# A change to a kernel

A Trainium2 kernel in raw Bass. Each change is traced through the code before it is run; then its result is given, and at the end why.

## The kernel

This version passes the check below. Parts that the changes do not touch are left out, as marked.

~~~python
from contextlib import ExitStack
import concourse.bass as bass
from concourse import mybir
ALU = mybir.AluOpType
ACT = mybir.ActivationFunctionType
AX = mybir.AxisListType
F32 = mybir.dt.float32
BF16 = mybir.dt.bfloat16
U32 = mybir.dt.uint32
P = 128
CREDIT = 4
class Flag:
# ... lines 13 to 16 left out
    def value(self, place, at):
        part, k = place
# ... lines 19 to 26 left out
def but(n, flag):
    return flag, n
class Queue:
# ... lines 30 to 34 left out
    def wait(self, *flags):
        part = self.program.part
        for f in flags:
            f, back = f if isinstance(f, tuple) else (f, 0)
            self.items[part].append(("wait", f, (part, f.count[part] - back)))
    def do(self, fn, signal=None, apart=False):
        part = self.program.part
        if apart and self.items[part] and self.items[part][-1][0] == "wait":
            self.items[part].append(("hold", None, None))
        self.items[part].append(("do", fn, signal))
        if signal is not None:
            signal.count[part] += 1
# ... lines 47 to 63 left out
        self.part = "prologue"
# ... lines 65 to 78 left out
        for _ in short:
            pass
def build_block_stack(nc, d):
    BATCH, SEQ, D = d["x"].shape
    KD = D // P
    GT = 4
    G = GT * P
    GROUPS = SEQ // G
    HEADS, HD = 16, 16
    WINDOW = 128
    FF = d["mlp_w1T"].shape[1]
    KF = FF // P
    ED = d["out_wT"].shape[0]
    KE = ED // P
    NS = d["A_log"].shape[1]
    RANK = d["dt_wT"].shape[0]
    TAPS = d["conv_w"].shape[1]
    EXPERTS, _, MFF = d["W1"].shape
    KM = MFF // P
    EPS = 1e-5
    MASKED = -1e30
    QSCALE = float(HD) ** -0.5
    PAIRS = HEADS // 2
# ... lines 102 to 107 stand in the diff
        def sb(name, shape, dt=F32):
            return ctx.enter_context(nc.sbuf_tensor(name, shape, dt))
        def flag(name, step=1):
            f = Flag(nc, ctx, name, step)
# ... lines 112 to 114 left out
        banks = [ctx.enter_context(nc.psum_tensor(f"bank{i}", [P, 512], F32)) for i in range(8)]
        filled = [flag(f"filled{i}") for i in range(8)]
        drained = [flag(f"drained{i}") for i in range(8)]
        w_qkv = sb("w_qkv", [P, KD, 3 * D])
        w_o = sb("w_o", [P, KD, D])
        w_1 = sb("w_1", [P, KD, FF])
        w_2 = sb("w_2", [P, KF, D])
        w_r = sb("w_r", [P, KD, D])
        w_k = sb("w_k", [P, KD, D])
        w_v = sb("w_v", [P, KD, D])
        w_in = sb("w_in", [P, KD, 2 * ED])
        w_x = sb("w_x", [P, KE, RANK + 2 * NS])
# ... lines 127 to 133 left out
        a_neg = sb("a_neg", [P, KE, NS])
        b2_rows = sb("b2_rows", [P, D])
        ident = sb("ident", [P, P])
# ... lines 137 to 140 left out
        power = sb("power", [P, GT])
        spare = sb("spare", [P, 4])
        col = {}
        at_col = 0
        for name, n in (("ln1_g", KD), ("ln1_b", KD), ("ln2_g", KD), ("ln2_b", KD), ("mlp_b1", KF),
                        ("mu_r", KD), ("mu_k", KD), ("dt_b", KE), ("D", KE),
                        ("even", 1), ("odd", 1)):
            col[name] = vecs[:, at_col:at_col + n]
            at_col += n
        assert at_col <= 64
        x_in = sb("x_in", [P, GT, D])
        y = sb("y", [P, GT, D])
        z = sb("z", [P, GT, D])
        x1 = sb("x1", [P, GROUPS, GT, D])
        stats = sb("stats", [P, GT, 6])
        mean_var = sb("mean_var", [P, GT, 2])
        rstd = sb("rstd", [P, GT])
# ... lines 158 to 173 stand in the diff
        xp_tail = sb("xp_tail", [P, KE, TAPS - 1])
        zs = sb("zs", [P, KE, G])
        xc = sb("xc", [P, KE, G])
        dbc = sb("dbc", [RANK + 2 * NS, G])
        delta = sb("delta", [P, KE, G])
        u = sb("u", [P, KE, G])
        state = sb("state", [P, NS, KE])
        region_s = sb("region_s", [P, 4 * KE * H])
        bx = region_s[:, 0:2 * KE * H].rearrange("p (r e t) -> p r e t", r=2, e=KE)
# ... lines 183 to 188 stand in the diff
        mean = sb("mean", [P, KD])
        scores = sb("scores", [1, 8])
        top = sb("top", [1, 8])
        top_i = sb("top_i", [1, 8], U32)
        e_b1 = sb("e_b1", [P, KM])
        e_b2 = sb("e_b2", [1, D])
        c_dram = nc.dram_tensor("c_rows_dram", (NS, G), F32, kind="Internal").ap()
# ... lines 196 to 201 left out
        x_landed = flag("x_landed", 16)
        c_stored = flag("c_stored", 16)
        c_landed = [flag(f"c_landed{i}", 16) for i in range(2)]
        w_picked = flag("w_picked", 16)
# ... lines 206 to 217 stand in the diff
        x_view = d["x"].rearrange("b (g t p) c -> (b g) p t c", g=GROUPS, p=P)
        out_view = d["out"].rearrange("b (g t p) c -> (b g) p t c", g=GROUPS, p=P)
        def flat(ap):
            return ap.rearrange("p t c -> p (t c)")
        def normalize(src, dst, ready, free=()):
            dve.wait(ready, f["ln_stats"], f["ln_rstd"])
            for t in range(GT):
                dve.do(lambda e, at, t=t: e.bn_stats(stats[:, t, :], src[:, t, :]),
                       signal=f["ln_stats"] if t == GT - 1 else None)
            dve.wait(f["ln_stats"])
            for t in range(GT):
                dve.do(lambda e, at, t=t: e.bn_aggr(mean_var[:, t, :], stats[:, t, :]), apart=True,
                       signal=f["ln_stats"] if t == GT - 1 else None)
            pool.wait(f["ln_stats"], f["ln_out"])
            pool.do(lambda e, at: e.tensor_scalar(rstd[:, :], mean_var[:, :, 1], EPS, None, ALU.add),
                    apart=True, signal=f["ln_rstd"])
            pool.wait(f["ln_rstd"])
            pool.do(lambda e, at: e.tensor_tensor(rstd[:, :], rstd[:, :], power[:, :], ALU.pow),
                    signal=f["ln_rstd"])
            dve.wait(f["ln_rstd"], *filled[0:4], *free)
            for t in range(GT):
                dve.do(lambda e, at, t=t: e.tensor_scalar(
                    dst[:, t, :], src[:, t, :], mean_var[:, t, 0:1], rstd[:, t:t + 1],
                    ALU.subtract, ALU.mult), signal=f["ln_out"] if t == GT - 1 else None)
        def transposed(src, pair, evacuate):
            pe.wait(f["ln_out"])
            for c in range(KD):
                bank = pair[c]
                pe.wait(drained[bank])
                for t in range(GT):
                    pe.do(lambda e, at, t=t, c=c, bank=bank: e.transpose(
                        banks[bank][:, t * P:(t + 1) * P], src[:, t, c * P:(c + 1) * P], ident[:, :]),
                        signal=filled[bank] if t == GT - 1 else None)
            for c in range(KD):
                act.wait(filled[pair[c]])
                act.do(evacuate(c, banks[pair[c]]), signal=drained[pair[c]])
        def product_T(bank, lhsT, rhs, parts, rows=P):
            pe.wait(drained[bank])
            for i in range(parts):
# ... lines 257 to 262 stand in the diff
                t = 2 * n + j
                for i in range(parts):
                    pe.do(lambda e, at, i=i, j=j, t=t: e.matmul(
                        banks[bank][:, j * D:(j + 1) * D], srcT(i, slice(t * P, (t + 1) * P)), weight(i),
                        start=(i == 0), stop=(i == parts - 1 and bias is None)),
                        signal=filled[bank] if (j == 1 and i == parts - 1 and bias is None) else None)
                if bias is not None:
                    pe.do(lambda e, at, j=j: e.matmul(
                        banks[bank][:, j * D:(j + 1) * D], ones_row[:, :], bias, start=False, stop=True),
# ... lines 272 to 278 stand in the diff
            yield 6
            normalize(y, z, f["ln_out"], [f["x2_ready"]])
            yield 6
# ... lines 282 to 295 stand in the diff
                bank = (2, 3, 0, 1)[m]
                product_T(bank, lambda i, m=m: w_qkv[:, i, m * P:(m + 1) * P],
                          lambda i: nT[:, i, 1:1 + G], KD)
                if m < KD:
                    act.wait(filled[bank], f["mix_used"], f["moe_used"])
                    for par, keep in enumerate(("even", "odd")):
                        act.do(lambda e, at, m=m, bank=bank, par=par, keep=keep: e.activation(
                            q_par[:, par, m, :], banks[bank][:, :], ACT.Copy, scale=col[keep]),
                            signal=drained[bank] if par else None)
                else:
                    dve.wait(filled[bank], f["carry_in"])
                    dve.do(lambda e, at, m=m, bank=bank: e.tensor_copy(
                        kT[:, m - KD, WINDOW:WINDOW + G], banks[bank][:, :]), signal=drained[bank])
                yield 1
            for n in range(GT // 2):
                bank = 2 + n
# ... lines 312 to 330 stand in the diff
                k, q = divmod(p, 4)
                rows = slice(32 * q, 32 * q + 32)
                mask = band_first if (g == 0 and c == 0) else band
                pe.wait(drained[bank])
# ... lines 335 to 337 left out
                for par in range(2):
                    pe.do(lambda e, at, par=par: e.matmul(
                        banks[bank][:, 256 * par:256 * par + 256],
                        q_par[rows, par, k, c * P:(c + 1) * P], kT[rows, k, c * P:(c + 2) * P],
                        start=False, stop=(par == 1), skip_group_check=True),
                        signal=filled[bank] if par == 1 else None)
                dve.wait(filled[bank])
# ... lines 345 to 409 stand in the diff
                dve.wait(filled[bank], f["ln_out"])
                dve.do(lambda e, at, n=n, bank=bank: e.tensor_tensor(
                    tiles(y, n), banks[bank][:, :], tiles(y, n), ALU.add), signal=drained[bank])
            yield 3
            dve.wait(drained[0], drained[1])
            pool.wait(drained[0], drained[1], f["x3_ready"])
            pool.do(lambda e, at: e.tensor_tensor(x1[:, g, :, :], x_in[:, :, :], y[:, :, :], ALU.add),
                    signal=f["base_sum"])
            if prefetch is not None:
                sp.wait(f["base_sum"])
                sp.do(lambda e, at: e.dma_start(
                    x_in[:, :, :], x_view[bass.ds(at["round"] * GROUPS + prefetch, 1)].rearrange(
                        "o p t c -> (o p) t c")), signal=x_landed)
            pool.wait(f["base_sum"])
            pool.do(lambda e, at: e.tensor_tensor(
                x1[:, g, :, :], x1[:, g, :, :],
                b2_rows[:, :].rearrange("p (o c) -> p o c", o=1).broadcast_to([P, GT, D]), ALU.add),
                signal=f["base_ready"])
            normalize(y, z, drained[1])
            yield 8
            transposed(z, (0, 1), lambda c, bank: lambda e, at: e.activation(
                nT[:, c, 1:1 + G], bank[:, :], ACT.Identity, bias=col["ln2_b"][:, c:c + 1],
                scale=col["ln2_g"][:, c:c + 1]))
            yield 4
            pe.wait(drained[0], drained[1], w_back)
            for m in range(KF):
# ... lines 436 to 442 stand in the diff
                if m % 4 == 3:
                    yield 4
            pe.wait(*drained[0:4])
            for n in range(GT // 2):
                bank = n
                product_rows(bank, n, lambda i, t: hT[:, i, t], lambda i: w_2[:, i, :], KF)
                dve.wait(filled[bank], f["base_ready"])
                dve.do(lambda e, at, n=n, bank=bank: e.tensor_tensor(
# ... lines 451 to 457 stand in the diff
                dve.do(lambda e, at: e.memset(nT[:, :, 0:1], 0.0), signal=f["front_zero"])
            else:
                dve.do(lambda e, at: e.tensor_copy(nT[:, :, 0:1], last_n[:, :, :]), signal=f["front_zero"])
            yield 7
            transposed(z, (0, 1), lambda c, bank: lambda e, at: e.activation(
                nT[:, c, 1:1 + G], bank[:, :], ACT.Copy))
            pool.wait(drained[0], drained[1], f["front_zero"], f["mlp_used"])
            pool.do(lambda e, at: e.tensor_tensor(diff, nT[:, :, 1:1 + G], nT[:, :, 0:G], ALU.subtract),
                    signal=f["diff_ready"])
            dve.wait(f["diff_ready"], f["mlp_used"])
            if g == 0:
                dve.do(lambda e, at: e.tensor_copy(last_n[:, :, :], nT[:, :, G:G + 1]))
            for a, mu in ((1, "mu_k"), (0, "mu_r")):
                for k in range(KD):
                    dve.do(lambda e, at, a=a, mu=mu, k=k: e.scalar_tensor_tensor(
                        out=mixT[:, a, k, :], in0=diff[:, k, :], scalar=col[mu][:, k:k + 1],
                        in1=nT[:, k, 0:G], op0=ALU.mult, op1=ALU.add), signal=f["mix_ready"])
            yield 8
            pe.wait(but(2, f["mix_ready"]))
            for m in range(KD):
                bank = 2 + m
                product_T(bank, lambda i, m=m: w_k[:, i, m * P:(m + 1) * P],
                          lambda i: mixT[:, 1, i, :], KD)
                act.wait(filled[bank])
                act.do(lambda e, at, m=m, bank=bank: e.activation(
                    aT[:, m, :], banks[bank][:, :], ACT.Relu), signal=drained[bank])
                pool.wait(drained[bank])
                pool.do(lambda e, at, m=m: e.tensor_tensor(aT[:, m, :], aT[:, m, :], aT[:, m, :], ALU.mult),
                        signal=f["k_sq"])
            yield 2
            pe.wait(f["mix_ready"])
            for n in range(GT // 2):
                bank = n
                product_rows(bank, n, lambda i, t: mixT[:, 0, i, t], lambda i: w_r[:, i, :], KD)
# ... lines 492 to 498 stand in the diff
                bank = 2 + n
                product_rows(bank, n, lambda i, t: aT[:, i, t], lambda i: w_v[:, i, :], KD)
                dve.wait(filled[bank], drained[0], drained[1])
                dve.do(lambda e, at, n=n, bank=bank: e.scalar_tensor_tensor(
                    out=tiles(z, n), in0=tiles(z, n), scalar=1.0, in1=banks[bank][:, :],
                    op0=ALU.add, op1=ALU.mult), signal=drained[bank])
            for n in range(GT // 2):
                dve.wait(drained[2 + n])
# ... lines 507 to 513 stand in the diff
            transposed(z, (0, 1), lambda c, bank: lambda e, at: e.activation(
                nT[:, c, 1:1 + G], bank[:, :], ACT.Copy))
            dve.wait(f["xp_used"], f["hc_used"], f["tail_ready"], f["hc_ready"])
            if g == 0:
# ... lines 518 to 522 left out
            for m in range(KE):
                bank = 2 + m
                product_T(bank, lambda i, m=m: w_in[:, i, m * P:(m + 1) * P],
                          lambda i: nT[:, i, 1:1 + G], KD)
                dve.wait(filled[bank], f["hc_ready"])
                dve.do(lambda e, at, m=m, bank=bank: e.tensor_copy(
                    xpT[:, m, TAPS - 1:TAPS - 1 + G], banks[bank][:, :]), signal=drained[bank])
            for m in range(KE):
                bank = (6, 7, 0, 1)[m]
                product_T(bank, lambda i, m=m: w_in[:, i, ED + m * P:ED + (m + 1) * P],
                          lambda i: nT[:, i, 1:1 + G], KD)
                act.wait(filled[bank], f["yg_ready"])
                act.do(lambda e, at, m=m, bank=bank: e.activation(
                    zs[:, m, :], banks[bank][:, :], ACT.Silu), signal=drained[bank])
            for m in range(KE):
                bank = 2 + m
                pe.wait(f["xp_ready"], drained[bank])
                product_T(bank, lambda i, m=m: conv_diag[:, m, i, :],
                          lambda i, m=m: xpT[:, m, i:i + G], TAPS)
# ... lines 542 to 548 stand in the diff
                        apart=True, signal=f["tail_ready"])
            pe.wait(drained[2], drained[3], drained[4], drained[5])
            product_T(6, lambda i: w_x[:, i, :], lambda i: xc[:, i, :], KE, rows=RANK + 2 * NS)
            act.wait(filled[6], c_stored)
            act.do(lambda e, at: e.activation(dbc[:, :], banks[6][0:RANK + 2 * NS, :], ACT.Copy),
                   signal=drained[6])
            sp.wait(drained[6], *c_landed)
            sp.do(lambda e, at: e.dma_start(c_dram, dbc[RANK + NS:RANK + 2 * NS, :]), signal=c_stored)
            sp.wait(c_stored)
            load_c(0)
            pe.wait(drained[6])
            for m in range(KE):
                bank = 2 + m
                product_T(bank, lambda i, m=m: w_dt[:, m * P:(m + 1) * P], lambda i: dbc[0:RANK, :], 1)
                dve.wait(filled[bank], f["yg_used"])
                dve.do(lambda e, at, m=m, bank=bank: e.tensor_scalar(
                    delta[:, m, :], banks[bank][:, :], col["dt_b"][:, m:m + 1], 40.0, ALU.add, ALU.min),
# ... lines 566 to 569 left out
            for m in range(KE):
                act.do(lambda e, at, m=m: e.activation(delta[:, m, :], delta[:, m, :], ACT.Ln, bias=1.0),
                       signal=f["sp_ln"])
            for m in range(KE):
                bank = 2 + m
                dve.wait(but(KE - 1 - m, f["sp_ln"]))
                dve.do(lambda e, at, m=m, bank=bank: e.scalar_tensor_tensor(
                    out=delta[:, m, :], in0=banks[bank][:, :], scalar=col["dt_b"][:, m:m + 1],
                    in1=delta[:, m, :], op0=ALU.add, op1=ALU.max), signal=drained[bank])
            for m in range(KE):
                dve.wait(drained[2 + m])
                dve.do(lambda e, at, m=m: e.tensor_tensor(
                    u[:, m, :], delta[:, m, :], xc[:, m, :], ALU.mult), signal=f["u_ready"])
        def load_c(block):
            half, n0 = divmod(block, NS // CB)
            sp.wait(f["hc_ready"])
            sp.do(lambda e, at: e.dma_start(
                c_rows[:, block % 2, :, :],
# ... lines 588 to 669 stand in the diff
                bank = n
                product_rows(bank, n, lambda i, t: delta[:, i, t], lambda i: w_out[:, i, :], KE)
                dve.wait(filled[bank], out_stored)
# ... lines 673 to 679 stand in the diff
            act.wait(f["mean_sum"])
            transposed(z, (2, 3), lambda c, bank: lambda e, at: e.activation(
                y4T[:, c, g * G:(g + 1) * G], bank[:, :], ACT.Copy, accum_out=sums[:, g, c:c + 1]))
        def route():
            dve.wait(drained[2], drained[3])
            dve.do(lambda e, at: e.tensor_tensor(mean[:, :], sums[:, 0, :], sums[:, 1, :], ALU.add),
                   signal=f["mean_sum"])
            dve.wait(f["mean_sum"])
            dve.do(lambda e, at: e.tensor_scalar(mean[:, :], mean[:, :], 1.0 / SEQ, None, ALU.mult),
                   signal=f["mean_ready"])
            pe.wait(f["mean_ready"], drained[0])
            for k in range(KD):
                pe.do(lambda e, at, k=k: e.matmul(banks[0][0:1, 0:EXPERTS], mean[:, k:k + 1],
                                                  w_route[:, k, :], start=(k == 0), stop=False))
            pe.do(lambda e, at: e.matmul(banks[0][0:1, 0:EXPERTS], ones_row[:, 0:1], b_route[:, :],
                                         start=False, stop=True), signal=filled[0])
            dve.wait(filled[0], f["pick_ready"])
# ... lines 697 to 702 left out
            sp.wait(f["pick_ready"], f["mlp_used"], f["moe_used"])
# ... lines 704 to 714 left out
        def expert(more):
            pe.wait(w_picked, *drained)
            for g in range(GROUPS):
                for m in range(KM):
                    bank = 2 + m % 6
                    product_T(bank, lambda i, m=m: w_1[:, i, m * P:(m + 1) * P],
                              lambda i, g=g: y4T[:, i, g * G:(g + 1) * G], KD)
                    act.wait(filled[bank], f["moe_used"], w_picked, f["mix_used"])
                    act.do(lambda e, at, m=m, bank=bank: e.activation(
                        hT[:, m, :], banks[bank][:, :], ACT.Relu, bias=e_b1[:, m:m + 1]),
                        signal=drained[bank])
                pe.wait(*drained)
                for n in range(GT // 2):
                    bank = n
                    product_rows(bank, n, lambda i, t: hT[:, i, t], lambda i: w_2[:, i, :], KM,
                                 bias=e_b2[:, :])
                    dve.wait(filled[bank], f["x3_ready"])
# ... lines 732 to 738 stand in the diff
                    x3[:, g, :, :]), signal=out_stored)
            if more:
                sp.wait(f["moe_used"])
                for dst, src in MLP_WEIGHTS:
# ... lines 743 to 747 left out
        def alone(stream):
            for _ in stream:
                pass
        pg.part = "prologue"
# ... lines 752 to 754 left out
        for part, last in (("body", False), ("epilogue", True)):
            pg.part = part
# ... lines 757 to 798 left out
        def _(e):
# ... lines 800 to 803 left out
            constants(e)
            run(e, sp)
            e.wait_ge(out_stored.sem, out_stored.step * (CREDIT + BATCH * GROUPS))
        @block.gpsimd
# ... lines 808 to 814 stand in the diff
            e.memset(kT[:, :, :], 0.0).then_inc(s_chain, 1)
            e.wait_ge(s_chain, 3)
            e.affine_select(out=ident[:, :], in_=ident[:, :], compare_op=ALU.not_equal, fill=1.0, base=0,
                            pattern=[[-1, P]], channel_multiplier=1).then_inc(s_chain, 1)
# ... lines 819 to 823 left out
            e.tensor_copy(ident_bf[:, :], ident[:, :])
# ... lines 825 to 830 left out
        def _(e):
            e.memset(col["even"], 0.0).then_inc(s_dve, 1)
# ... lines 833 to 838 left out
            e.tensor_scalar(col["odd"], col["even"], -1.0, QSCALE, ALU.mult, ALU.add).then_inc(s_dve, 1)
# ... lines 840 to 849 left out
        def _(e):
            e.wait_ge(s_w, 16 * len(WEIGHTS))
            e.activation(a_neg[:, :, :], a_neg[:, :, :], ACT.Exp).then_inc(s_act, 1)
            e.wait_ge(s_act, 1)
            e.activation(a_neg[:, :, :], a_neg[:, :, :], ACT.Copy, scale=-1.0).then_inc(s_act, 1)
# ... lines 855 to 857 left out
        def _(e):
# ... lines 859 to 897 left out
~~~

## The check

Each version is built for the chip and then run in the instruction-level simulator with its race detector on. The run must end, and the outputs must be finite and agree with the reference within bounds. A version can fail by a data race, a semaphore race, a deadlock, NaN or inf, wrong values, a read of memory that it has not written, or a refusal by the build. The simulator fills memory that was never written with NaN and refuses most reads of bytes that still belong to an earlier tile.

## Change 1, to the kernel above

~~~diff
--- before.py
+++ after.py
@@ -102,6 +102,7 @@
     H = G // 2
     CB = 4
     RING, LAG = 4, 2
+    ATT = 2.2
     FRONT_US, SCAN_US = 150.0, 96.0
     assert WINDOW == P and SEQ % G == 0 and HD == 16
     with ExitStack() as ctx:
@@ -158,16 +159,15 @@
         nT = sb("nT", [P, KD, 1 + G])
         last_n = sb("last_n", [P, KD, 1])
         kT = sb("kT", [P, KD, WINDOW + G])
-        v_pad = sb("v_pad", [P, 1 + GT, PAIRS, 2, 2, HD])
+        v_rows = sb("v_rows", [P, 1 + GT, D])
         neg_max = sb("neg_max", [P, HEADS])
-        den = sb("den", [P, HEADS])
+        den = sb("den", [P, 2, HEADS])
         rden = sb("rden", [P, HEADS])
         aT = sb("aT", [P, KD, G])
         probT = sb("probT", [P, 2, 2, 2 * P])
-        region_f = sb("region_f", [P, 5120])
+        region_f = sb("region_f", [P, KF * G])
         q_par = region_f[:, 0:4 * G].rearrange("p (a k t) -> p a k t", a=2, k=KD)
         prob = region_f[:, 4 * G:4 * G + 2048].rearrange("p (r a k) -> p r a k", r=RING, a=2)
-        dgs = region_f[:, 4 * G + 2048:4 * G + 3072].rearrange("p (r a k) -> p r a k", r=RING, a=2)
         hT = region_f[:, 0:KF * G].rearrange("p (f t) -> p f t", t=G)
         mixT = region_f[:, 0:4 * G].rearrange("p (a k t) -> p a k t", a=2, k=KD)
         diff = region_f[:, 4 * G:6 * G].rearrange("p (k t) -> p k t", k=KD)
@@ -183,6 +183,7 @@
         hc = region_s[:, 2 * KE * H:4 * KE * H].rearrange("p (r e t) -> p r e t", r=2, e=KE)
         xpT = region_s[:, 0:KE * (TAPS - 1 + G)].rearrange("p (e t) -> p e t", e=KE)
         c_rows = sb("c_rows", [P, 2, CB, H])
+        decay = sb("decay", [P, RING, 2, H])
         x3 = sb("x3", [P, GROUPS, GT, D])
         y4T = sb("y4T", [P, KD, SEQ])
         sums = sb("sums", [P, GROUPS, KD])
@@ -206,12 +207,12 @@
         w_back = flag("w_back", 16)
         out_stored = flag("out_stored", 16)
         f = {n: flag(n) for n in (
-            "ln_stats", "ln_rstd", "ln_out", "carry_in", "q_ready", "kv_ready", "keys_used",
-            "neg_max_ready", "rden_ready", "diag_ready", "turned", "probT_ready", "probT_used",
+            "ln_stats", "ln_rstd", "ln_out", "carry_in", "keys_used",
+            "neg_max_ready", "rden_ready", "probT_used",
             "aT_ready", "y1_ready", "base_sum", "base_ready", "mlp_used", "x1_ready",
             "last_ready", "front_zero", "diff_ready", "mix_ready", "mix_used", "k_sq", "gated", "x2_ready",
             "xp_ready", "xp_used", "tail_ready", "xc_ready", "sp_in", "sp_exp", "sp_ln", "u_ready",
-            "bx_ready", "h_ready", "hc_ready", "hc_used", "state_ready", "yd_ready", "yg_ready", "yg_used",
+            "bx_ready", "decay_ready", "h_ready", "hc_ready", "hc_used", "state_ready", "yd_ready", "yg_ready", "yg_used",
             "x3_ready", "mean_sum", "mean_ready", "max_ready", "pick_ready", "moe_used", "out_ready")}
         pg = Program([ctx.enter_context(nc.semaphore(f"held{n}")) for n in range(5)])
         pe, act, dve, pool, sp = pg.pe, pg.act, pg.dve, pg.pool, pg.sp
@@ -257,6 +258,9 @@
                 pe.do(lambda e, at, i=i: e.matmul(banks[bank][0:rows, :], lhsT(i), rhs(i),
                                                   start=(i == 0), stop=(i == parts - 1)),
                       signal=filled[bank] if i == parts - 1 else None)
+        def products_done(done):
+            pe.wait(*filled)
+            pe.do(lambda e, at: e.nop(), signal=done)
         def product_rows(bank, n, srcT, weight, parts, bias=None):
             pe.wait(drained[bank])
             for j in range(2):
@@ -272,7 +276,7 @@
                         signal=filled[bank] if j == 1 else None)
         def tiles(t, n):
             return flat(t[:, 2 * n:2 * n + 2, :])
-        ROWS_B, DECAY, Y = 4, 5, (6, 7)
+        ROWS_B, Y = (4, 5), (6, 7)
         def front(s, g, prefetch):
             normalize(x_in, y, x_landed, [f["base_ready"]])
             dve.wait(f["ln_out"])
@@ -282,14 +286,13 @@
             transposed(z, (0, 1), lambda c, bank: lambda e, at: e.activation(
                 nT[:, c, 1:1 + G], bank[:, :], ACT.Identity, bias=col["ln1_b"][:, c:c + 1],
                 scale=col["ln1_g"][:, c:c + 1]))
-            pool.wait(f["keys_used"], f["kv_ready"])
+            pool.wait(f["keys_used"], drained[3])
             if g == 0:
                 pool.do(lambda e, at: e.memset(kT[:, :, 0:WINDOW], 0.0), apart=True)
-                pool.do(lambda e, at: e.memset(v_pad[:, 0, :, :, :, :], 0.0), signal=f["carry_in"])
+                pool.do(lambda e, at: e.memset(v_rows[:, 0, :], 0.0), signal=f["carry_in"])
             else:
                 pool.do(lambda e, at: e.tensor_copy(kT[:, :, 0:WINDOW], kT[:, :, G:G + WINDOW]), apart=True)
-                pool.do(lambda e, at: e.tensor_copy(v_pad[:, 0, :, :, :, :], v_pad[:, GT, :, :, :, :]),
-                        signal=f["carry_in"])
+                pool.do(lambda e, at: e.tensor_copy(v_rows[:, 0, :], v_rows[:, GT, :]), signal=f["carry_in"])
             yield 4
             pe.wait(drained[0], drained[1])
             for m in range(2 * KD):
@@ -312,19 +315,11 @@
                 product_rows(bank, n, lambda i, t: nT[:, i, 1 + t.start:1 + t.stop],
                              lambda i: w_qkv[:, i, 2 * D:3 * D], KD)
                 dve.wait(filled[bank], f["carry_in"])
-                for j in range(2):
-                    for par in range(2):
-                        dve.do(lambda e, at, n=n, j=j, par=par, bank=bank: e.tensor_copy(
-                            v_pad[:, 1 + 2 * n + j, :, par, par, :],
-                            banks[bank][:, j * D:(j + 1) * D].rearrange(
-                                "p (a b d) -> p a b d", b=2, d=HD)[:, :, par, :]),
-                            signal=(drained[bank] if n < GT // 2 - 1 else f["kv_ready"])
-                            if (j == 1 and par == 1) else None)
+                dve.do(lambda e, at, n=n, bank=bank: e.tensor_copy(
+                    flat(v_rows[:, 1 + 2 * n:3 + 2 * n, :]), banks[bank][:, :]), signal=drained[bank])
                 yield 1.5
-            dve.wait(f["kv_ready"])
-            dve.do(lambda e, at: e.memset(spare[:, 0:1], 0.0), signal=drained[3])
             work = [(c, p) for c in range(GT) for p in range(PAIRS)]
-            pe.wait(f["kv_ready"], drained[0], drained[1], drained[2], drained[3])
+            pe.wait(*drained[0:4])
             def scores_of(n):
                 c, p = work[n]
                 bank, r = n % 2, n % RING
@@ -345,65 +340,73 @@
                 dve.do(lambda e, at: e.tensor_reduce(
                     neg_max[:, 2 * p:2 * p + 2], banks[bank][:, :].rearrange("p (a k) -> p a k", a=2),
                     AX.X, ALU.max, negate=True), signal=f["neg_max_ready"])
-                act.wait(f["neg_max_ready"], but(RING - LAG - 1, drained[2]))
+                act.wait(f["neg_max_ready"], but(RING - LAG, filled[2]))
                 for par in range(2):
                     h = 2 * p + par
                     act.do(lambda e, at, par=par, h=h: e.activation(
                         prob[:, r, par, :], banks[bank][:, 256 * par:256 * par + 256], ACT.Exp,
-                        bias=neg_max[:, h:h + 1], accum_out=den[:, h:h + 1]),
+                        bias=neg_max[:, h:h + 1], accum_out=den[:, c % 2, h:h + 1]),
                         signal=drained[bank] if par else None)
-                dve.wait(drained[bank])
-                dve.do(lambda e, at: e.reciprocal(rden[:, 2 * p:2 * p + 2], den[:, 2 * p:2 * p + 2]),
-                       signal=f["rden_ready"])
-                pool.wait(f["rden_ready"], but(RING - LAG - 1, drained[2]))
-                pool.do(lambda e, at: e.tensor_tensor(
-                    dgs[:, r, :, :],
-                    ident[:, :].rearrange("p (o k) -> p o k", o=1).broadcast_to([P, 2, P]),
-                    rden[:, 2 * p:2 * p + 2].rearrange("p (a o) -> p a o", o=1).broadcast_to([P, 2, P]),
-                    ALU.mult), signal=f["diag_ready"])
-            def turn(n, ahead):
+            def turn(n):
                 bank, r = 2, n % RING
-                pe.wait(drained[bank], but(ahead, f["diag_ready"]))
+                pe.wait(drained[bank], drained[n % 2])
                 for par in range(2):
                     for half in range(2):
-                        pe.do(lambda e, at, par=par, half=half: e.matmul(
+                        pe.do(lambda e, at, par=par, half=half: e.transpose(
                             banks[bank][:, (2 * par + half) * P:(2 * par + half + 1) * P],
-                            prob[:, r, par, half * P:(half + 1) * P], dgs[:, r, par, :],
-                            start=True, stop=True), signal=filled[bank] if par and half else None)
-                act.wait(filled[bank], but(1, f["probT_used"]) if n else f["probT_used"])
+                            prob[:, r, par, half * P:(half + 1) * P], ident[:, :]),
+                            signal=filled[bank] if par and half else None)
+                act.wait(filled[bank], f["probT_used"])
                 act.do(lambda e, at: e.activation(
                     flat(probT[:, n % 2, :, :]), banks[bank][:, :], ACT.Copy), signal=drained[bank])
             def values_of(n):
                 c, p = work[n]
                 bank = 3
-                k, q = divmod(p, 4)
                 if p == 0:
                     pe.wait(drained[bank])
                 pe.wait(drained[2])
                 for i, (par, half) in enumerate(((0, 0), (0, 1), (1, 0), (1, 1))):
+                    h = 2 * p + par
                     last = filled[bank] if p == PAIRS - 1 else f["probT_used"]
-                    pe.do(lambda e, at, i=i, par=par, half=half: e.matmul(
-                        banks[bank][32 * q:32 * q + 32, k * P:(k + 1) * P],
-                        v_pad[:, c + half, p, par, :, :].rearrange("p b d -> p (b d)"),
+                    pe.do(lambda e, at, par=par, half=half, h=h: e.matmul(
+                        banks[bank][:, h * HD:(h + 1) * HD],
                         probT[:, n % 2, par, half * P:(half + 1) * P],
-                        start=(i == 0), stop=(i == 3)), signal=last if i == 3 else None)
+                        v_rows[:, c + half, h * HD:(h + 1) * HD],
+                        start=(half == 0), stop=(half == 1)), signal=last if i == 3 else None)
                 if p == PAIRS - 1:
-                    act.wait(filled[bank], f["k_sq"])
-                    act.do(lambda e, at: e.activation(
-                        aT[:, :, c * P:(c + 1) * P],
-                        banks[bank][:, 0:KD * P].rearrange("p (k t) -> p k t", k=KD), ACT.Copy),
-                        signal=drained[bank])
-                    pe.wait(drained[bank])
-                    pe.do(lambda e, at: e.nop(), signal=f["probT_used"])
-            for n in range(len(work) + LAG + 1):
+                    products_done(f["probT_used"])
+                    dve.wait(filled[bank], filled[2])
+                    dve.do(lambda e, at: e.reciprocal(rden[:, :], den[:, c % 2, :]), signal=f["rden_ready"])
+                    dve.wait(f["rden_ready"])
+                    dve.do(lambda e, at: e.tensor_tensor(
+                        z[:, c % 2, :].rearrange("p (h k) -> p h k", k=HD),
+                        banks[bank][:, 0:D].rearrange("p (h k) -> p h k", k=HD),
+                        rden[:, :].rearrange("p (h o) -> p h o", o=1).broadcast_to([P, HEADS, HD]),
+                        ALU.mult), signal=drained[bank])
+            def turn_out(c):
+                bank = 2
+                pe.wait(drained[bank], drained[3])
+                for k in range(KD):
+                    pe.do(lambda e, at, k=k: e.transpose(
+                        banks[bank][:, k * P:(k + 1) * P], z[:, c % 2, k * P:(k + 1) * P], ident[:, :]),
+                        signal=filled[bank] if k == KD - 1 else None)
+                act.wait(filled[bank], f["k_sq"])
+                act.do(lambda e, at: e.activation(
+                    aT[:, :, c * P:(c + 1) * P],
+                    banks[bank][:, 0:KD * P].rearrange("p (k t) -> p k t", k=KD), ACT.Copy),
+                    signal=drained[bank])
+            for n in range(len(work) + LAG + 2):
+                if LAG + 1 <= n <= len(work) + LAG:
+                    values_of(n - LAG - 1)
+                if n > LAG + 1 and (n - LAG - 1) % PAIRS == 0:
+                    turn_out((n - LAG - 1) // PAIRS - 1)
+                if LAG <= n < len(work) + LAG:
+                    turn(n - LAG)
                 if n < len(work):
                     scores_of(n)
-                if LAG <= n < len(work) + LAG:
-                    turn(n - LAG, min(LAG, len(work) - 1 - (n - LAG)))
-                if n >= LAG + 1:
-                    values_of(n - LAG - 1)
-                yield 2.2
-            pe.do(lambda e, at: e.nop(), signal=f["keys_used"])
+                yield ATT
+            products_done(f["keys_used"])
+            pe.wait(drained[2])
             for n in range(GT // 2):
                 bank = n
                 product_rows(bank, n, lambda i, t: aT[:, i, t], lambda i: w_o[:, i, :], KD)
@@ -436,7 +439,7 @@
                 bank = (2, 3, 0, 1)[m % 4]
                 product_T(bank, lambda i, m=m: w_1[:, i, m * P:(m + 1) * P],
                           lambda i: nT[:, i, 1:1 + G], KD)
-                act.wait(filled[bank], f["keys_used"], f["diag_ready"])
+                act.wait(filled[bank], f["keys_used"])
                 act.do(lambda e, at, m=m, bank=bank: e.activation(
                     hT[:, m, :], banks[bank][:, :], ACT.Gelu, bias=col["mlp_b1"][:, m:m + 1]),
                     signal=drained[bank])
@@ -451,7 +454,7 @@
                     tiles(x1[:, g, :, :], n), banks[bank][:, :], tiles(x1[:, g, :, :], n), ALU.add),
                     signal=drained[bank])
                 yield 3.5
-            pe.do(lambda e, at: e.nop(), signal=f["mlp_used"])
+            products_done(f["mlp_used"])
             normalize(x1[:, g, :, :], z, drained[1])
             dve.wait(f["diff_ready"], f["mix_ready"])
             if g == 0:
@@ -492,7 +495,7 @@
                 act.wait(filled[bank])
                 act.do(lambda e, at, n=n, bank=bank: e.activation(
                     tiles(z, n), banks[bank][:, :], ACT.Tanh, scale=0.5), signal=drained[bank])
-            pe.do(lambda e, at: e.nop(), signal=f["mix_used"])
+            products_done(f["mix_used"])
             yield 2
             pe.wait(f["k_sq"])
             for n in range(GT // 2):
@@ -507,7 +510,7 @@
                 dve.do(lambda e, at, n=n: e.scalar_tensor_tensor(
                     out=tiles(x1[:, g, :, :], n), in0=tiles(z, n), scalar=0.5,
                     in1=tiles(x1[:, g, :, :], n), op0=ALU.mult, op1=ALU.add), signal=f["x2_ready"])
-            pe.do(lambda e, at: e.nop(), signal=f["keys_used"])
+            products_done(f["keys_used"])
             yield 3
         def middle(g):
             normalize(x1[:, g, :, :], z, f["x2_ready"])
@@ -542,7 +545,7 @@
                 act.wait(filled[bank])
                 act.do(lambda e, at, m=m, bank=bank: e.activation(
                     xc[:, m, :], banks[bank][:, :], ACT.Silu), signal=drained[bank])
-            pe.do(lambda e, at: e.nop(), signal=f["xp_used"])
+            products_done(f["xp_used"])
             if g == 0:
                 pool.wait(f["xp_used"])
                 pool.do(lambda e, at: e.tensor_copy(xp_tail[:, :, :], xpT[:, :, G:G + TAPS - 1]),
@@ -588,82 +591,110 @@
                 c_dram[n0 * CB:(n0 + 1) * CB, half * H:(half + 1) * H].rearrange(
                     "(o n) t -> o n t", o=1).broadcast_to([P, CB, H])), signal=c_landed[block % 2])
         def scan(g):
-            steps = [(half, n) for half in range(2) for n in range(NS)]
+            steps = [(half, n, part) for half in range(2) for n in range(NS) for part in range(2)]
+            def place(k):
+                half, n, part = steps[k]
+                return half, n, part, slice(2 * part, 2 * part + 2), slice(half * H, (half + 1) * H)
             def rows_b(i):
-                half, n = steps[i]
+                half, n, _, _, ts = place(2 * i)
+                bank = ROWS_B[i % 2]
                 sel = ident[RANK:RANK + 2 * NS, RANK + n:RANK + n + 1].broadcast_to([2 * NS, P])
-                pe.wait(drained[ROWS_B])
-                pe.do(lambda e, at: e.matmul(banks[ROWS_B][:, 0:H], sel,
-                                             dbc[RANK:RANK + 2 * NS, half * H:(half + 1) * H],
-                                             start=True, stop=True), signal=filled[ROWS_B])
-            def times_b(i, part, behind):
-                half, n = steps[i]
-                es = slice(2 * part, 2 * part + 2)
-                dve.wait(filled[ROWS_B], f["u_ready"], but(behind, f["hc_ready"]), but(1, f["state_ready"]),
-                         f["xp_used"], f["tail_ready"])
+                pe.wait(drained[bank])
+                pe.do(lambda e, at: e.matmul(banks[bank][:, 0:H], sel, dbc[RANK:RANK + 2 * NS, ts],
+                                             start=True, stop=True), signal=filled[bank])
+            def states_behind(k):
+                return 0 if k < 2 or (g == GROUPS - 1 and k >= NS * 2) else 1
+            def times_b(k):
+                half, n, part, es, ts = place(k)
+                bank = ROWS_B[k // 2 % 2]
+                dve.wait(filled[bank], f["u_ready"], but(2 if k > 1 else 0, f["hc_ready"]),
+                         but(states_behind(k), f["state_ready"]), f["xp_used"], f["tail_ready"])
                 dve.do(lambda e, at: e.tensor_tensor(
-                    bx[:, i % 2, es, :], u[:, es, half * H:(half + 1) * H],
-                    banks[ROWS_B][:, 0:H].rearrange("p (o t) -> p o t", o=1).broadcast_to([P, 2, H]),
-                    ALU.mult), signal=drained[ROWS_B] if part else f["bx_ready"])
+                    bx[:, k // 2 % 2, es, :], u[:, es, ts],
+                    banks[bank][:, 0:H].rearrange("p (o t) -> p o t", o=1).broadcast_to([P, 2, H]),
+                    ALU.mult), signal=drained[bank] if part else f["bx_ready"])
+            def decays(k):
+                half, n, part, es, ts = place(k)
+                act.wait(f["u_ready"], but(1 if k > 3 else 0, f["h_ready"]))
+                for j in range(2):
+                    act.do(lambda e, at, j=j: e.activation(
+                        decay[:, k % RING, j, :], delta[:, 2 * part + j, ts], ACT.Exp,
+                        scale=a_neg[:, 2 * part + j, n:n + 1]), signal=f["decay_ready"] if j else None)
+            def run_h(k):
+                half, n, part, es, ts = place(k)
+                first = g == 0 and half == 0
+                dve.wait(but(min(2, len(steps) - 1 - k), f["decay_ready"]), but(states_behind(k), f["state_ready"]))
+                if part == 0 or k == len(steps) - 1:
+                    dve.wait(f["bx_ready"], drained[ROWS_B[0]], drained[ROWS_B[1]])
+                for j in range(2):
+                    m = 2 * part + j
+                    dve.do(lambda e, at, j=j, m=m: e.tensor_tensor_scan(
+                        bx[:, k // 2 % 2, m, :], decay[:, k % RING, j, :], bx[:, k // 2 % 2, m, :],
+                        0.0 if first else state[:, n, m:m + 1], ALU.mult, ALU.add),
+                        signal=f["h_ready"] if j else None)
+            def times_c(k):
+                half, n, part, es, ts = place(k)
+                i = k // 2
+                pool.wait(f["h_ready"], but(2, f["hc_used"]), c_landed[i // CB % 2])
+                pool.do(lambda e, at: e.tensor_tensor(
+                    hc[:, i % 2, es, :], bx[:, i % 2, es, :],
+                    c_rows[:, (i // CB) % 2, i % CB:i % CB + 1, :].broadcast_to([P, 2, H]), ALU.mult),
+                    signal=f["hc_ready"])
+            def keep_state(k):
+                half, n, part, es, ts = place(k)
+                if not (g == GROUPS - 1 and half == 1):
+                    act.wait(f["h_ready"])
+                    act.do(lambda e, at: e.activation(
+                        state[:, n, es], bx[:, k // 2 % 2, es, H - 1], ACT.Copy), signal=f["state_ready"])
+            def sum_n(k):
+                half, n, part, es, ts = place(k)
+                bank = Y[part]
+                if n == 0:
+                    pe.wait(drained[bank])
+                pe.wait(f["hc_ready"])
+                pe.do(lambda e, at: e.matmul(
+                    banks[bank][:, :], ident[:, :], flat(hc[:, k // 2 % 2, es, :]),
+                    start=(n == 0), stop=(n == NS - 1)),
+                    signal=filled[bank] if n == NS - 1 else f["hc_used"])
+                if n == NS - 1:
+                    products_done(f["hc_used"])
+            def gate(half):
+                ts = slice(half * H, (half + 1) * H)
+                for m in range(KE):
+                    bank, j = Y[m // 2], m % 2
+                    dve.wait(filled[bank])
+                    dve.do(lambda e, at, m=m, bank=bank, j=j: e.scalar_tensor_tensor(
+                        out=xc[:, m, ts], in0=xc[:, m, ts], scalar=col["D"][:, m:m + 1],
+                        in1=banks[bank][:, j * H:(j + 1) * H], op0=ALU.mult, op1=ALU.add),
+                        signal=drained[bank] if j else None)
+                dve.wait(drained[Y[0]], drained[Y[1]], f["decay_ready"])
+                dve.do(lambda e, at: e.tensor_tensor(
+                    delta[:, :, ts], xc[:, :, ts], zs[:, :, ts], ALU.mult), signal=f["yg_ready"])
             pe.wait(drained[6])
-            rows_b(0)
-            times_b(0, 0, 0)
-            times_b(0, 1, 0)
-            rows_b(1)
-            for i, (half, n) in enumerate(steps):
-                if i % CB == 0 and i // CB + 1 < 2 * NS // CB:
-                    load_c(i // CB + 1)
-                for part in range(2):
-                    es = slice(2 * part, 2 * part + 2)
-                    act.wait(drained[DECAY], f["u_ready"])
-                    for j in range(2):
-                        act.do(lambda e, at, j=j, half=half, n=n, part=part: e.activation(
-                            banks[DECAY][:, j * H:(j + 1) * H],
-                            delta[:, 2 * part + j, half * H:(half + 1) * H], ACT.Exp,
-                            scale=a_neg[:, 2 * part + j, n:n + 1]), signal=filled[DECAY] if j else None)
-                    dve.wait(filled[DECAY], drained[ROWS_B] if i == 0 else but(0, f["bx_ready"]))
-                    for j in range(2):
-                        m = 2 * part + j
-                        first = g == 0 and half == 0
-                        dve.do(lambda e, at, j=j, m=m, n=n, i=i, first=first: e.tensor_tensor_scan(
-                            bx[:, i % 2, m, :], banks[DECAY][:, j * H:(j + 1) * H], bx[:, i % 2, m, :],
-                            0.0 if first else state[:, n, m:m + 1], ALU.mult, ALU.add),
-                            signal=drained[DECAY] if j else None)
-                    pool.wait(drained[DECAY], but(3, f["hc_used"]), c_landed[i // CB % 2])
-                    pool.do(lambda e, at, i=i, es=es: e.tensor_tensor(
-                        hc[:, i % 2, es, :], bx[:, i % 2, es, :],
-                        c_rows[:, (i // CB) % 2, i % CB:i % CB + 1, :].broadcast_to([P, 2, H]), ALU.mult),
-                        signal=f["hc_ready"])
-                    if n == 0:
-                        pe.wait(drained[Y[part]])
-                    pe.wait(f["hc_ready"])
-                    pe.do(lambda e, at, i=i, es=es, n=n, part=part: e.matmul(
-                        banks[Y[part]][:, :], ident[:, :], flat(hc[:, i % 2, es, :]),
-                        start=(n == 0), stop=(n == NS - 1)),
-                        signal=filled[Y[part]] if n == NS - 1 else f["hc_used"])
-                    if n == NS - 1:
-                        pe.do(lambda e, at: e.nop(), signal=f["hc_used"])
-                    if not (g == 1 and half == 1):
-                        act.wait(drained[DECAY])
-                        act.do(lambda e, at, i=i, n=n, es=es: e.activation(
-                            state[:, n, es], bx[:, i % 2, es, H - 1], ACT.Copy), signal=f["state_ready"])
-                    if i + 1 < len(steps):
-                        times_b(i + 1, part, 2)
-                        if part and i + 2 < len(steps):
-                            rows_b(i + 2)
-                if n == NS - 1:
-                    for m in range(KE):
-                        bank, j = Y[m // 2], m % 2
-                        dve.wait(filled[bank])
-                        dve.do(lambda e, at, m=m, bank=bank, j=j, half=half: e.scalar_tensor_tensor(
-                            out=xc[:, m, half * H:(half + 1) * H], in0=xc[:, m, half * H:(half + 1) * H],
-                            scalar=col["D"][:, m:m + 1], in1=banks[bank][:, j * H:(j + 1) * H],
-                            op0=ALU.mult, op1=ALU.add), signal=drained[bank] if j else None)
-                    dve.wait(drained[Y[0]], drained[Y[1]], filled[DECAY])
-                    dve.do(lambda e, at, half=half: e.tensor_tensor(
-                        delta[:, :, half * H:(half + 1) * H], xc[:, :, half * H:(half + 1) * H],
-                        zs[:, :, half * H:(half + 1) * H], ALU.mult), signal=f["yg_ready"])
-                yield 3.0
+            for i in range(2):
+                rows_b(i)
+            for k in range(2):
+                decays(k)
+            times_b(0)
+            for k in range(len(steps) + 1):
+                if k < len(steps):
+                    if k % (2 * CB) == 0 and k // (2 * CB) + 1 < 2 * NS // CB:
+                        load_c(k // (2 * CB) + 1)
+                    if k + 2 < len(steps):
+                        decays(k + 2)
+                    if k + 1 < len(steps):
+                        times_b(k + 1)
+                    run_h(k)
+                if k:
+                    sum_n(k - 1)
+                    keep_state(k - 1)
+                if k < len(steps):
+                    times_c(k)
+                    if k % 2 == 0 and k and k // 2 + 1 < 2 * NS:
+                        rows_b(k // 2 + 1)
+                if k and k % (2 * NS) == 0:
+                    gate(k // (2 * NS) - 1)
+                yield 1.5
         def back(g):
             pe.wait(f["yg_ready"])
             for n in range(GT // 2):
@@ -673,7 +704,7 @@
                 dve.do(lambda e, at, n=n, bank=bank: e.tensor_tensor(
                     tiles(x3[:, g, :, :], n), banks[bank][:, :], tiles(x1[:, g, :, :], n), ALU.add),
                     signal=drained[bank])
-            pe.do(lambda e, at: e.nop(), signal=f["yg_used"])
+            products_done(f["yg_used"])
             dve.wait(drained[0], drained[1])
             dve.do(lambda e, at: e.memset(spare[:, 2:3], 0.0), signal=f["x3_ready"])
             normalize(x3[:, g, :, :], z, f["x3_ready"])
@@ -732,7 +763,7 @@
                     dve.do(lambda e, at, g=g, n=n, bank=bank: e.tensor_tensor(
                         tiles(x3[:, g, :, :], n), banks[bank][:, :], tiles(x3[:, g, :, :], n), ALU.add),
                         signal=drained[bank])
-                pe.do(lambda e, at: e.nop(), signal=f["moe_used"])
+                products_done(f["moe_used"])
                 sp.wait(drained[0], drained[1])
                 sp.do(lambda e, at, g=g: e.dma_start(
                     out_view[bass.ds(at["round"] * GROUPS + g, 1)].rearrange("o p t c -> (o p) t c"),
@@ -808,7 +839,7 @@
         def _(e):
             e.memset(ident[:, :], 0.0).then_inc(s_chain, 1)
             e.memset(band[:, :, :, :], 0.0).then_inc(s_chain, 1)
-            e.memset(v_pad[:, :, :, :, :, :], 0.0)
+            e.memset(v_rows[:, :, :], 0.0)
             e.memset(spare[:, :], 0.0)
             e.memset(ones_row[:, :], 1.0)
             e.memset(power[:, :], -0.5)
~~~

### Trace

**Step 1. The diff, hunk by hunk.**
- 102: `ATT = 2.2`, a yield weight.
- 158: `v_pad` becomes `v_rows [P,1+GT,D]`; `den` gets two halves; `region_f` shrinks to `KF*G`; `dgs` goes.
- 183: new SBUF `decay [P,RING,2,H]`.
- 206: five flags go, `decay_ready` is added.
- 257, 276: `products_done` (wait on all `filled`, then a nop); `ROWS_B=(4,5)`, no PSUM `DECAY`.
- 282–315: the carry copy and V evacuation use `v_rows` and `drained[3]`.
- 345–409: attention transposes `prob` without scaling, multiplies by V per head into bank 3, divides into `z`, and transposes back through bank 2 into `aT`.
- 436: the `diag_ready` wait goes.
- 451–542, 673, 732: bare nops become `products_done`.
- 588: the scan is software-pipelined over k = (half, n, part).

**Step 2. Space and overlays.** D = 256 since KD*P holds 16 heads of 16, GT = 4, G = 512, H = 256. `v_rows` saves 1280 floats (5120 B), `decay` adds 2048 floats (8192 B), `den` adds 64 B. `prob` ends at 4*512+2048 = 4096 floats. The old `hT` fitted in 5120, so KF ≤ 10; FF is not printed. With KF = 8 the region saves 4096 B, the net is −960 B, and `prob` fits exactly.

**Step 3. Can waits form a cycle?** `Queue.wait` records `f.count[part] - back` at emission. Every wait therefore names increments emitted earlier, whatever the interleaving of front and scan. `products_done` waits on PE's own earlier matmuls. No cycle follows from the printed lines.

**Step 4. `products_done`.** The Trainium skill (PSUM page) says a trailing nop's increment is not a completion signal. Here `pe.wait(*filled)` precedes the nop, and the last product of each group signals a `filled`. PE matmuls complete in order, so all reads before it are finished. For `probT_used`, the p = 7 matmul signals `filled[3]`, then the nop; the mixed sources stay in order.

**Step 5. V and keys.** The V copy writes `v_rows[:,1+2n:3+2n,:]`, 512 columns from the bank, signalling `drained[2]` and `drained[3]`. The carry pool copy waits `keys_used, drained[3]`. Is the `kT` write covered without `kv_ready`? Those DVE copies precede the bank-3 V copy on the FIFO DVE, so `drained[3]` covers them. PE reads of `v_rows` close through `keys_used`. The initial memset has the new name.

**Step 6. `prob` ring.** Iteration n emits `values_of(n-3)`, perhaps `turn_out`, `turn(n-2)`, `scores_of(n)`. The exp overwrites slot n%4 last read by turn(n-4), and waits `but(2, filled[2])`. At n = 4 the last increments are turns 0, 1, 2; less two leaves turn 0. At n = 11, `turn_out(0)` lies between turns 8 and 9, so the wait reaches turn 8, which is stricter. At n = 31, turns 29 and 28 are excluded and 27 is done.

**Step 7. `turn` and `probT`.** `turn(m)` waits `drained[m%2]`; `scores_of(m+2)` is emitted after it, so this is exp m. ACT then waits the full `probT_used`, which includes values_of(m-1). Slot m%2 was last read by m-2. The matmul is lhsT = keys × queries, rhs = keys × 16, out = queries × 16; start on half 0, stop on half 1. Its `start` clears the bank's bits, but every earlier head's group is already closed and its data stays.

**Step 8. Division.** Could DVE read `den` early? `filled[3]` of p = 7 needs `drained[2]` of each turn, which needs each exp. Could ACT rewrite `den[c%2]` early? exp(8c+16) waits `neg_max_ready` from a DVE op later than the reciprocal emitted at n = 8c+10, and DVE itself waited `rden_ready`. The multiply has one PSUM input and one SBUF input, legal on VectorE.

**Step 9. `z` as scratch.** LN1's reading of `z` ended before Q/K products began (`drained[0], drained[1]`). `z[c%2]` is rewritten two chunks later after waiting `filled[2]`, beyond `turn_out(c)`. The next `normalize(y, z, ...)` waits `filled[0:4]`. Turn-outs fall at n = 11, 19, 27, 35, and range(36) reaches 35. The added `pe.wait(drained[2])` orders the final `aT` copy before `w_o`. The scan does not touch `z`. The dispatch of streams is left out.

**Step 10. Row banks.** rows_b(0), rows_b(1) fill banks 4 and 5. At k = 2, rows_b(2) waits `drained[4]` from times_b(1), emitted at k = 0; times_b(4) comes at k = 3. At k = 4, rows_b(3) waits times_b(3). The last is i = 2NS−1 at k = 4NS−4.

**Step 11. `bx` reuse and same-engine RAW.** times_b(K), emitted at K−1, follows times_c(K−2); less two `hc_ready` gives K−4, exactly the slot's old reader. The latest keep_state is K−3; less one gives K−4. In the last group's half 1 there are no new states, and `states_behind` returns 0, a full wait. For the RAW, run_h at even k waits `bx_ready` and both `drained`, covering times_b(k) and times_b(k+1). Odd k therefore reads bytes already waited for.

**Step 12. `decay`.** decays(K) is emitted at K−2, after run_h(K−3); less one leaves run_h(K−4), the old reader. At K = 4 that is run_h(0). run_h(k) waits back by min(2, L−1−k): two in the middle, one at L−2, zero at L−1. The scan has two SBUF inputs, both from partition 0.

**Step 13. `hc`, `state`, C rows.** times_c(k) follows sum_n(k−1); less two reaches k−3, beyond k−4. `hc`'s first bytes overlap `xpT` (2060 floats against 2048), but times_b waited `xp_used, tail_ready`, chaining through `h_ready`. `state` for half 1 was kept 2NS steps before. load_c(b+1) at k = 8b waits times_c(8b−1), the end of block b−1 in that slot.

**Step 14. Gate.** gate(0) at k = 2NS follows sum_n(2NS−1), so both Y banks are signalled. It overwrites `delta` half 0 after the full `decay_ready`, beyond all half-0 reads. sum_n(2NS) then waits `drained[Y[0]]`. gate(1) runs at k = 4NS, which the extended loop reaches.

**Step 15. `bx` into the next `xpT`.** Is the last keep_state ordered before middle's DVE writes, with no `state_ready` wait there? The bulk writes wait products of `nT`, which ACT copied after keep_state. The head columns, at offsets 0–2, 515–517, 1030–1032, 1545–1547, avoid the state columns 255, 511, and so on.

**Step 16. Removed waits.** `diag_ready` guarded the pool's `dgs` writes, which no longer exist. `hT` over `prob` and `q_par` needs PE reads finished, closed by `keys_used`.

**Step 17. Weighing.** No fault was found. The riskiest new access is times_b's reuse of `bx`, closed with no slack by `but(2 if k > 1 else 0, f["hc_ready"])` and `but(states_behind(k), f["state_ready"])`. What remains open is the left-out lines of `Flag`, `run` and the stream dispatch. The forecast is a pass.

Verdict before the run: it passes the check (chance of passing: 84 in 100).

### Result

The version passed the check.

## Why change 1 passed

A near version failed with a data race:

~~~text
RaceCondition: Single-core race (core 0)
WRITE(region_s) without proper synchronization with prior op READ(region_s) which is Activation instruction #5110, but this WRITE is only synchronized with Activation instructions through #5109.
Prior Instruction I-8902 : ACT Activation wait:S[h_ready]>=997 out=[dt.float32@state_set+62:[[64, 128], [1, 2]]] in=[dt.float32@region_s_set+1791:[[4096, 128], [256, 2]], 0, 1, 0] func=ActivationFunctionType.Copy  update:S[state_ready]++1
[cut]
~~~

From that version to this one:

~~~diff
--- before.py
+++ after.py
@@ -603,9 +603,11 @@
                 pe.do(lambda e, at: e.matmul(banks[bank][:, 0:H], sel, dbc[RANK:RANK + 2 * NS, ts],
                                              start=True, stop=True), signal=filled[bank])
+            def states_behind(k):
+                return 0 if k < 2 or (g == GROUPS - 1 and k >= NS * 2) else 1
             def times_b(k):
                 half, n, part, es, ts = place(k)
                 bank = ROWS_B[k // 2 % 2]
                 dve.wait(filled[bank], f["u_ready"], but(2 if k > 1 else 0, f["hc_ready"]),
-                         but(1 if k > 1 else 0, f["state_ready"]), f["xp_used"], f["tail_ready"])
+                         but(states_behind(k), f["state_ready"]), f["xp_used"], f["tail_ready"])
                 dve.do(lambda e, at: e.tensor_tensor(
                     bx[:, k // 2 % 2, es, :], u[:, es, ts],
@@ -622,5 +624,5 @@
                 half, n, part, es, ts = place(k)
                 first = g == 0 and half == 0
-                dve.wait(but(min(2, len(steps) - 1 - k), f["decay_ready"]), but(1, f["state_ready"]))
+                dve.wait(but(min(2, len(steps) - 1 - k), f["decay_ready"]), but(states_behind(k), f["state_ready"]))
                 if part == 0 or k == len(steps) - 1:
                     dve.wait(f["bx_ready"], drained[ROWS_B[0]], drained[ROWS_B[1]])
~~~

The tightest place is reuse of `bx` while ACT's `keep_state` still reads its last column. `times_b(K)` is emitted one iteration early, when the newest `keep_state` is K−3. Normally `but(1, f["state_ready"])` therefore reaches K−4, the slot's old reader, with no slack.

That count breaks once states stop. In the last group `keep_state` adds none for half 1, so its last increment is k = 31. `times_b(35)` reuses that slot, and one back reaches only k = 30.

The message fits. `region_s_set+1791` is 1024 + 2·256 + 255: slot 1, part 1, column H−1. `state_set+62` is n = 15, part 1. The write is synchronized through #5109, but the read is #5110, one short. The message does not name the writer; it is likely `times_b(35)`, the first write to that slot and part after the read.

`states_behind` returns 0 for `g == GROUPS - 1 and k >= NS * 2`, so `times_b(34)` and `times_b(35)` wait for k = 31 itself. `run_h` uses the same function. The deciding rule comes from the code: `but(n, flag)` counts increments actually emitted, so a fixed distance with no slack is right only while every step emits at least one. The message confirms the missing order. On a chip, not run.

The trace in hindsight. The forecast was right. Step 11 decided it: it counted K−3 as the latest `keep_state`, one back as K−4, and closed the last group's half 1 with the full wait of `states_behind`. That is the near version's fault exactly. Step 2 took KF = 8 without a printed FF, step 9 left the stream dispatch open, and step 15 relied on head-column writes that are not printed. The result settles these doubts for the simulator only.

To carry over. When a pipelined loop waits a fixed number of increments behind a flag that some iterations skip, recount the wait for the first iterations after the increments stop, against the last reader of the reused slot.
